# A change to a kernel

A Trainium2 kernel in Tile. Each change is traced through the code before it is run; then its result is given, and at the end why.

## The inputs

From the reference program:

~~~python
kernel_name = 'mk_prb_d2_jaxref_r8_1bbb47'
~~~

The reference program's inputs, by name, type and shape:

~~~text
L0_attn_x: float32 [2, 1024, 256]
L0_attn_Wq: float32 [256, 256]
L0_attn_bq: float32 [256]
L0_attn_Wk: float32 [256, 64]
L0_attn_bk: float32 [64]
L0_attn_Wv: float32 [256, 64]
L0_attn_bv: float32 [64]
L0_attn_Wo: float32 [256, 256]
L0_attn_bo: float32 [256]
L0_ffn_w_gating: float32 [2, 256, 1024]
L0_ffn_w_linear: float32 [1024, 256]
L1_attn_wq: float32 [256, 256]
L1_attn_wk: float32 [256, 256]
L1_attn_wv: float32 [256, 256]
L1_attn_wo: float32 [256, 256]
L1_attn_inv_freq: float32 [8]
L1_ffn_w_gate_up: float32 [2048, 256]
L1_ffn_w_proj: float32 [256, 1024]
~~~

## The kernel

This version passes the check below. Parts that the changes do not touch are left out, as marked.

~~~python
from contextlib import ExitStack
import concourse.bass as bass
import concourse.tile as tile
from concourse import mybir
from concourse.masks import make_identity
from concourse._compat import with_exitstack
F32 = mybir.dt.float32
BF = mybir.dt.bfloat16
I32 = mybir.dt.int32
U16 = mybir.dt.uint16
AF = mybir.ActivationFunctionType
ALU = mybir.AluOpType
AX = mybir.AxisListType
PSUM = bass.MemoryType.PSUM
P = 128
NB = 2
T = 1024
D = 256
NT = NB * T // P
HID = 1024
NHC = HID // P
NH0, KV0, HD0 = 32, 8, 8
MAIN = [(0, 0), (0, 1), (1, 0), (1, 1), (0, 2), (2, 0)]
REST = [(48, 1, 2), (56, 2, 1), (112, 2, 2)]
NMAIN = len(MAIN) * HD0
AUG = 120
ROWS = AUG + 3
NEG = -1e30
RATE = 540.0
LEAD = 20
LN_EPS = 1e-5
RMS_EPS = 2.0**-23
# ... lines 33 to 35 left out
def two_layers(ctx: ExitStack, tc: tile.TileContext, a: dict, out: bass.AP):
    nc = tc.nc
    cp = ctx.enter_context(tc.tile_pool(name="const", bufs=1))
    x_flat = a["x"].rearrange("b t d -> (b t) d")
    xs = []
    for i in range(NT):
        x_i = cp.tile([P, D], F32, tag=f"x{i}", name=f"x{i}")
        nc.sync.dma_start(out=x_i, in_=x_flat[i * P : (i + 1) * P, :])
        xs.append(x_i)
    xnT = [cp.tile([P, 2, 512], F32, tag=f"xnT{n}", name=f"xnT{n}") for n in range(4)]
    ident = cp.tile([P, P], F32, tag="ident", name="ident")
    make_identity(nc, ident)
    ident_bf = cp.tile([P, P], BF, tag="ident_bf", name="ident_bf")
    nc.vector.tensor_copy(ident_bf, ident)
    mask_q = cp.tile([P, P], BF, tag="mask_q", name="mask_q")
    mask_k = cp.tile([P, P], BF, tag="mask_k", name="mask_k")
    for m, sign in ((mask_q, 1), (mask_k, -1)):
        nc.gpsimd.memset(m, 0.0)
        nc.gpsimd.affine_select(
            out=m, in_=m, compare_op=ALU.is_ge, fill=NEG, base=0, pattern=[[-sign, P]], channel_multiplier=sign
        )
    groups = cp.tile([P, P], BF, tag="groups", name="groups")
# ... lines 58 to 60 left out
    ones = cp.tile([P, 1], F32, tag="ones", name="ones")
    nc.vector.memset(ones, 1.0)
    rope = cp.tile([P, 2, T], F32, tag="rope", name="rope")
    bo_bc = cp.tile([P, D], F32, tag="bo", name="bo_bc")
    bv_bc = cp.tile([P, 64], F32, tag="bv", name="bv_bc")
    bq = cp.tile([P, 2, 2], F32, tag="bq", name="bq")
    bk = cp.tile([64, 2], F32, tag="bk", name="bk")
    def load_small():
        nc.sync.dma_start(out=rope, in_=a["rope0"])
        nc.sync.dma_start(out=bo_bc, in_=a["bo"][None, :].to_broadcast([P, D]))
        nc.sync.dma_start(out=bv_bc, in_=a["bv"][None, :].to_broadcast([P, 64]))
        nc.sync.dma_start(out=bq, in_=a["bq"])
        nc.sync.dma_start(out=bk, in_=a["bk"])
    def load_weights(names):
        w = []
        for name in names:
            n = a[name].shape[1]
            t = cp.tile([P, 2, n], F32, tag=name, name=name)
            nc.sync.dma_start(out=t, in_=a[name].rearrange("(k p) n -> p k n", p=P))
            w.append(t)
        return w
    wgu = cp.tile([P, 2, 2 * HID], F32, tag="wgu", name="wgu")
    wp = cp.tile([P, NHC, D], F32, tag="wp", name="wp")
    def rsqrt(pool, src, n, eps, name):
        v = pool.tile([P, n], F32, tag="rs_v", name=f"rs_v{name}")
        s = pool.tile([P, n], F32, tag="rs_s", name=f"rs_s{name}")
        y = pool.tile([P, n], F32, tag="rs_y", name=f"rs_y{name}")
        nc.vector.tensor_scalar(v, src, eps, None, ALU.add)
        nc.scalar.activation(s, v, AF.Sqrt)
        nc.vector.reciprocal(y, s)
        nc.vector.tensor_mul(s, y, y)
        nc.vector.tensor_mul(s, s, v)
        nc.vector.tensor_scalar(s, s, -0.5, 1.5, ALU.mult, ALU.add)
        nc.vector.tensor_mul(y, y, s)
        return y
    def layernorm(L):
        with tc.tile_pool(name=f"ln{L}", bufs=3) as lp, tc.tile_pool(name=f"ln{L}ps", bufs=4, space=PSUM) as pp:
            for b in range(NB):
                mv = lp.tile([P, 8, 2], F32, tag="mv", name=f"mv{L}_{b}")
                for i in range(8):
                    st = lp.tile([P, 6], F32, tag="st", name=f"st{L}_{b}_{i}")
# ... lines 102 to 104 left out
                for c in range(2):
                    ps = [pp.tile([P, 512], F32, tag="t", name=f"lnt{L}_{b}_{c}_{k}") for k in range(2)]
                    for i in range(4):
                        n = 4 * c + i
                        xn = lp.tile([P, D], F32, tag="xn", name=f"xn{L}_{b}_{n}")
# ... lines 110 to 116 left out
    def e4m3(pool, dst, src, n, check, name):
        wide = src.dtype == F32
        e = pool.tile([P, n], I32 if wide else U16, tag="e4_e", name=f"e4e{name}")
# ... lines 120 to 124 left out
        s = pool.tile([P, n], F32, tag="e4_s", name=f"e4s{name}")
        nc.gpsimd.tensor_tensor(s, src, m, ALU.add)
        nc.vector.tensor_tensor(dst, s, m, ALU.subtract)
        if check:
            y = pool.tile([P, n], BF, tag="e4_y", name=f"e4y{name}")
            nc.vector.tensor_scalar(y, dst, E4_BIG, None, ALU.mult)
            nc.vector.scalar_tensor_tensor(dst, y, 0.0, dst, ALU.mult, ALU.add)
    def ffn0():
        with ExitStack() as es:
            wpool = es.enter_context(tc.tile_pool(name="f0w", bufs=1))
            pool = es.enter_context(tc.tile_pool(name="f0", bufs=2))
            ps_gu = es.enter_context(tc.tile_pool(name="f0gu", bufs=3, space=PSUM))
            ps_o = es.enter_context(tc.tile_pool(name="f0o", bufs=2, space=PSUM))
            wg = wpool.tile([P, 2, 2, HID], BF, tag="wg", name="wg")
            wl = wpool.tile([P, NHC, D], BF, tag="wl", name="wl")
            for g in range(2):
                for k in range(2):
                    st = pool.tile([P, HID], F32, tag="wst", name=f"wgst{g}{k}", bufs=3)
                    nc.gpsimd.dma_start(out=st, in_=a["w_gating"][g, k * P : (k + 1) * P, :])
                    e4m3(pool, wg[:, g, k, :], st, HID, True, f"wg{g}{k}")
            for h in range(2):
                st = pool.tile([P, HID], F32, tag="wst", name=f"wlst{h}", bufs=3)
# ... lines 147 to 151 left out
            for n in range(4):
                xq = pool.tile([P, 2, 512], BF, tag="xq", name=f"xq{n}")
# ... lines 154 to 156 left out
                act = pool.tile([P, NHC, 512], BF, tag="act", name=f"act{n}")
                for h2 in range(NHC // 2):
                    nm = f"{n}_{h2}"
                    y = []
                    for g in range(2):
                        ps = ps_gu.tile([P, 2, 512], F32, tag="gu", name=f"gu{nm}_{g}")
# ... lines 163 to 172 left out
                        yb = pool.tile([P, 1024], BF, tag=f"y{g}", name=f"y{nm}_{g}")
# ... lines 174 to 176 left out
                    w1 = pool.tile([P, 1024], BF, tag="w1", name=f"w1{nm}")
                    w2 = pool.tile([P, 1024], BF, tag="w2", name=f"w2{nm}")
# ... lines 179 to 195 left out
                for i in range(4):
                    po = ps_o.tile([P, D], F32, tag="o", name=f"f0o{n}_{i}")
# ... lines 198 to 205 left out
                    ob = pool.tile([P, D], BF, tag="ob", name=f"ob{n}_{i}")
# ... lines 207 to 210 left out
    def ternary(pool, psp, dst, src, name):
        w = pool.tile([P, 512], BF, tag="tw", name=f"tw{name}", bufs=1)
        nc.gpsimd.dma_start(out=w if len(src.shape) == 2 else w.rearrange("p (c d) -> p c d", d=D), in_=src)
        m = pool.tile([P, 512], BF, tag="tm", name=f"tm{name}", bufs=1)
        nc.vector.tensor_scalar(m.bitcast(U16), w.bitcast(U16), 0x7FFF, None, ALU.bitwise_and)
        ps = psp.tile([P, 512], F32, tag="t", name=f"tps{name}")
        nc.tensor.matmul(ps, groups, m, start=True, stop=True)
        s = pool.tile([P, 512], BF, tag="ts", name=f"ts{name}", bufs=1)
        nc.vector.tensor_scalar(s, ps, 1.0 / 64.0, TERN_MIN, ALU.mult, ALU.max)
        lo = pool.tile([P, 512], BF, tag="tl", name=f"tl{name}", bufs=1)
# ... lines 221 to 242 left out
    def rope_tables():
        f = cp.tile([P, 8], F32, tag="r_f", name="r_f")
        nc.sync.dma_start(out=f, in_=a["inv_freq"][None, :].to_broadcast([P, 8]))
        ti = cp.tile([P, 8], I32, tag="r_ti", name="r_ti")
        nc.gpsimd.iota(ti, pattern=[[P, 8]], base=0, channel_multiplier=1)
        t = cp.tile([P, 8], F32, tag="r_t", name="r_t")
        nc.vector.tensor_copy(t, ti)
        ang = cp.tile([P, 8, 8], F32, tag="r_ang", name="r_ang")
# ... lines 251 to 253 left out
        turns = cp.tile([P, 2, 64], F32, tag="r_turns", name="r_turns")
        r = cp.tile([P, 2, 64], F32, tag="r_r", name="r_r")
# ... lines 256 to 267 left out
        cs = cp.tile([P, 2, 8, 8], F32, tag="r_cs", name="r_cs")
        sc = cp.tile([P, 2, 8, 8], F32, tag="r_sc", name="r_sc")
# ... lines 270 to 273 left out
    def layer1(w, cs, sc):
        wqk, wv, wo = w
        NH, HD = 16, 16
        with ExitStack() as es:
            pool = es.enter_context(tc.tile_pool(name="l1", bufs=2))
            ps_gu = es.enter_context(tc.tile_pool(name="l1gu", bufs=2, space=PSUM))
            ps_m = es.enter_context(tc.tile_pool(name="l1m", bufs=4, space=PSUM))
            def attend(i, oT):
                n, c = divmod(i, 4)
                lhs = [xnT[n][:, k, c * P : (c + 1) * P] for k in range(2)]
                pqk = ps_m.tile([P, 512], F32, tag="m", name=f"pqk{i}")
                pv = ps_m.tile([P, D], F32, tag="m", name=f"pv{i}")
# ... lines 286 to 288 left out
                v = pool.tile([P, D], F32, tag="v", name=f"v1_{i}")
# ... lines 290 to 292 left out
                qk = pool.tile(shape, F32, tag="qk", name=f"qk{i}")
                qk2 = pool.tile(shape, F32, tag="qk2", name=f"qk2_{i}")
# ... lines 295 to 304 left out
                prod = pool.tile(cube, F32, tag="prod", name=f"prod{i}", bufs=3)
# ... lines 306 to 311 left out
                s = pool.tile([P, NH, NH], F32, tag="s", name=f"s1_{i}")
                nc.vector.tensor_reduce(s, prod, AX.X, ALU.add)
                m = pool.tile([P, NH], F32, tag="m1", name=f"m1_{i}")
# ... lines 315 to 317 left out
                z = pool.tile([P, NH], F32, tag="z1", name=f"z1_{i}")
# ... lines 319 to 321 left out
                prod2 = pool.tile(cube, F32, tag="prod", name=f"prod2_{i}", bufs=3)
# ... lines 323 to 328 left out
                o = pool.tile([P, NH, HD], F32, tag="o1", name=f"o1_{i}")
                nc.vector.tensor_reduce(o, prod2, AX.X, ALU.add)
                pt = ps_m.tile([P, 2, P], F32, tag="m", name=f"pt{i}")
# ... lines 332 to 336 left out
            def ffn(n):
                h = pool.tile([P, NHC, 512], F32, tag="h", name=f"h{n}")
                ss = pool.tile([P, 512], F32, tag="ss", name=f"ss{n}")
                for hc in range(NHC):
                    nm = f"{n}_{hc}"
                    ps = ps_gu.tile([P, 2, 512], F32, tag="gu", name=f"f1gu{nm}")
# ... lines 343 to 354 left out
                    if hc:
                        sq = pool.tile([P, 512], F32, tag="sq", name=f"sq{nm}")
# ... lines 357 to 359 left out
                pss = ps_m.tile([P, 4], F32, tag="m", name=f"pss{n}")
                for i in range(4):
                    nc.tensor.matmul(pss[:, i : i + 1], ss[:, i * P : (i + 1) * P], ones, start=True, stop=True)
                ms = pool.tile([P, 4], F32, tag="ms", name=f"ms{n}")
                nc.vector.tensor_scalar(ms, pss, 1.0 / HID, None, ALU.mult)
                inv = rsqrt(pool, ms, 4, RMS_EPS, f"f1_{n}")
                for i in range(4):
                    po = ps_m.tile([P, D], F32, tag="m", name=f"f1o{n}_{i}")
# ... lines 368 to 373 left out
            for n in range(4):
                oT = pool.tile([P, 2, 512], F32, tag="oT", name=f"oT{n}")
# ... lines 376 to 378 left out
                for i in range(4):
                    po = ps_m.tile([P, D], F32, tag="m", name=f"a1o{n}_{i}")
                    for k in range(2):
                        nc.tensor.matmul(
                            po, oT[:, k, i * P : (i + 1) * P], wo[:, k, :], start=(k == 0), stop=(k == 1)
                        )
                    t = 4 * n + i
                    nc.vector.tensor_add(xs[t], xs[t], po)
                    nc.sync.dma_start(out=out[t // 8, (t % 8) * P : (t % 8 + 1) * P, :], in_=xs[t])
    def attention0(w, side):
        wq, wk, wv, wo = w
        scale = 1.0 / HD0**0.5
        with ExitStack() as es:
            pool = es.enter_context(tc.tile_pool(name="a0", bufs=2))
            es.enter_context(tc.manual_schedule(engines={mybir.EngineType.PE}))
            dram = es.enter_context(tc.tile_pool(name="a0d", bufs=2, space=bass.MemoryType.DRAM))
            ps_s = es.enter_context(tc.tile_pool(name="a0s", bufs=2, space=PSUM))
            ps_t = es.enter_context(tc.tile_pool(name="a0t", bufs=3, space=PSUM))
            ps_acc = es.enter_context(tc.tile_pool(name="a0acc", bufs=1, space=PSUM))
            units = side(pool, ps_t)
            kst, vst, qst, scratch = {}, {}, {}, {}
            qbuf = []
            for n in range(3):
                q = pool.tile([ROWS, NH0, 256], BF, tag=f"qst{n}", name=f"qst{n}", bufs=1)
                nc.gpsimd.memset(q[:112], 0.0)
                qbuf.append(q)
            def split(y, n, np_, name):
                parts = pool.tile([P, 3, 512], BF, tag="parts", name=f"pt{name}")
                nc.scalar.copy(parts[:np_, 0, :n], y)
                r = pool.tile([P, 512], F32, tag="rest", name=f"rest{name}", bufs=1)
                nc.gpsimd.tensor_tensor(r[:np_, :n], y, parts[:np_, 0, :n], ALU.subtract)
                nc.scalar.copy(parts[:np_, 1, :n], r[:np_, :n])
                nc.gpsimd.tensor_tensor(parts[:np_, 2, :n], r[:np_, :n], parts[:np_, 1, :n], ALU.subtract)
                return parts
            def project(weights, lo, m, width, bias, b, c, name):
                ps = ps_s.tile([P, 2, 512], F32, tag="s", name=f"{name}p")
                for e in range(2):
                    for k in range(2):
                        nc.tensor.matmul(
                            ps[:m, e, :],
                            weights[:, k, e * width + lo : e * width + lo + m],
                            xnT[2 * b + c][:, k, :],
                            start=(k == 0),
                            stop=(k == 1),
                        )
                cs = slice(c * 512, (c + 1) * 512)
                y = []
                for e in range(2):
                    t = pool.tile([P, 512], F32, tag=f"y{e}", name=f"{name}y{e}", bufs=1)
                    nc.vector.scalar_tensor_tensor(
                        t[:m], ps[:m, e, :], bias[:, e : e + 1], rope[:m, e, cs], ALU.add, ALU.mult
                    )
                    y.append(t[:m])
                nc.gpsimd.tensor_tensor(y[0], y[0], y[1], ALU.add)
                return split(y[0], 512, m, name)
            def prepare_k(b, c):
                if b not in kst:
                    kst[b] = pool.tile([ROWS, KV0, T], BF, tag="kst", name=f"kst{b}")
                    nc.gpsimd.memset(kst[b][96:], 1.0)
                parts = project(wk, 0, 64, 64, bk, b, c, f"k{b}{c}")
                scr = dram.tile([3, 64, 512], BF, tag="kscr", name=f"kscr{b}{c}")
                nc.sync.dma_start(out=scr.rearrange("a p t -> p a t"), in_=parts[:64])
                rows = [(at + HD0 * n, ka) for n, (_, ka) in enumerate(MAIN) for at in (0, 64)]
                for lo, ka in rows + [(lo, ka) for lo, _, ka in REST]:
                    nc.sync.dma_start(
                        out=kst[b][lo : lo + HD0, :, c * 512 : (c + 1) * 512],
                        in_=scr[ka].rearrange("(h d) t -> d h t", d=HD0),
                    )
            def prepare_q(b, c):
                scr = dram.tile([3, 256, 512], BF, tag="qscr", name=f"qscr{b}{c}")
                for u in range(2):
                    parts = project(wq, u * P, P, 256, bq[:, :, u], b, c, f"q{b}{c}{u}")
                    nc.sync.dma_start(out=scr[:, u * P : (u + 1) * P, :].rearrange("a p t -> p a t"), in_=parts)
                scratch[b, c] = scr
            def load_q(b, c):
                scr = scratch[b, c // 2]
                q = qbuf[(4 * b + (3 - c if b else c)) % 3]
                qst[b, c] = q
                t = slice(c % 2 * 256, c % 2 * 256 + 256)
                for n, (qa, _) in enumerate(MAIN):
                    for e in range(2):
                        lo = 64 * e + HD0 * n
                        nc.sync.dma_start(
                            out=q[lo : lo + HD0].rearrange("p (s e) t -> p e s t", e=2)[:, e],
                            in_=scr[qa, :, t].rearrange("(s e d) t -> e d s t", e=2, d=HD0)[e],
                        )
                for lo, qa, _ in REST:
                    nc.sync.dma_start(
                        out=q[lo : lo + HD0], in_=scr[qa, :, t].rearrange("(h d) t -> d h t", d=HD0)
                    )
            def prepare_v(b):
                v = pool.tile([P, 8, KV0, HD0 + 1], F32, tag="v", name=f"v0_{b}")
                nc.gpsimd.memset(v, 1.0)
                vst[b] = v
                for kt in range(8):
                    ps = ps_t.tile([P, KV0, HD0], F32, tag="t", name=f"vp0_{b}_{kt}")
                    for k in range(2):
                        nc.tensor.matmul(
                            ps.rearrange("p g d -> p (g d)"),
                            xnT[2 * b + kt // 4][:, k, (kt % 4) * P : (kt % 4 + 1) * P],
                            wv[:, k, :],
                            start=(k == 0),
                            stop=(k == 1),
                        )
                    nc.vector.tensor_tensor(
                        v[:, kt, :, 0:HD0], ps, bv_bc.rearrange("p (g d) -> p g d", d=HD0), ALU.add
                    )
            slot = 0
            later = []
            def after(slots, f):
                later.append((slot + slots, f))
            def tick():
                nonlocal slot
                slot += 1
                due = [f for at, f in later if at <= slot]
                later[:] = [x for x in later if x[0] > slot]
                for f in due:
                    f()
            mx = {}
            def max_unit(b, i, pairs, lo, width, part, masked):
                if (b, i) not in mx:
                    mx[b, i] = pool.tile([P, 2, NH0], F32, tag="mx", name=f"mx{b}{i}", bufs=3)
                at = i % 2 * P
                n = len(pairs)
                sc = ps_s.tile([P, 2, 512], F32, tag="s", name=f"m{b}{i}_{pairs[0]}_{part}")
                four = masked and width == P
                if four:
                    for e in range(2):
                        nc.tensor.matmul(
                            sc[:, e, :].rearrange("p (h k) -> p h k", h=4),
                            ident_bf,
                            mask_q[:, None, :].to_broadcast([P, 4, P]),
                            start=True,
                            stop=False,
                        )
                for s, p in enumerate(pairs):
                    for e in range(2):
                        rows = slice(64 * e, 64 * e + NMAIN)
                        nc.tensor.matmul(
                            sc[:, e, s * width : (s + 1) * width],
                            qst[b, i // 2][rows, 2 * p + e, at : at + P],
                            kst[b][rows, p // 2, lo : lo + width],
                            start=not four,
                            stop=s == n - 1 if four else not masked,
                        )
                    if masked and not four:
                        for e in range(2):
                            nc.tensor.matmul(
                                sc[:, e, (s + 1) * width - P : (s + 1) * width],
                                ident_bf,
                                mask_q,
                                start=False,
                                stop=True,
                            )
                nc.vector.tensor_reduce(
                    mx[b, i][:, part, 2 * pairs[0] : 2 * (pairs[0] + n)].rearrange("p (s e) -> p e s", e=2),
                    sc[:, :, : n * width].rearrange("p e (s k) -> p e s k", s=n),
                    AX.X,
                    ALU.max,
                    negate=True,
                )
            def take_max(b, i):
                m = mx.pop((b, i))
                parts = pool.tile([P, 3, NH0], BF, tag="mparts", name=f"mp{b}{i}")
                r = pool.tile([P, NH0], F32, tag="mrest", name=f"mr{b}{i}")
                if i > 3:
                    nc.vector.tensor_tensor(m[:, 0], m[:, 0], m[:, 1], ALU.min)
                nc.vector.tensor_copy(parts[:, 0], m[:, 0])
                nc.vector.tensor_tensor(r, m[:, 0], parts[:, 0], ALU.subtract)
                nc.vector.tensor_copy(parts[:, 1], r)
                nc.vector.tensor_tensor(parts[:, 2], r, parts[:, 1], ALU.subtract)
                after(4, lambda: turn_max(b, i, parts))
            def turn_max(b, i, parts):
                ps = ps_t.tile([P, P], BF, tag="t", name=f"mt{b}{i}")
                nc.tensor.transpose(ps[: 3 * NH0], parts.rearrange("p a h -> p (a h)"), ident_bf)
                mt = pool.tile([3 * NH0, P], BF, tag="mt", name=f"mts{b}{i}")
                nc.vector.tensor_copy(mt, ps[: 3 * NH0])
                at = i % 2 * P
                scr = dram.tile([3 * NH0, P], BF, tag="mscr", name=f"mscr{b}{i}")
                nc.sync.dma_start(out=scr, in_=mt)
                nc.sync.dma_start(
                    out=qst[b, i // 2][AUG : AUG + 3, :, at : at + P], in_=scr.rearrange("(a h) t -> a h t", a=3)
                )
            def max_units(b, i):
                if i > 3:
                    for p in range(16):
                        yield 1024, lambda p=p: max_unit(b, i, [p], 0, 512, 1, False)
                lo = 512 * (i // 4)
                width = (i % 4 + 1) * P
                n = (4, 2, 1, 1)[i % 4]
                for p in range(0, 16, n):
                    yield 2 * n * width, lambda p=p: max_unit(b, i, list(range(p, p + n)), lo, width, 0, True)
                yield 0, lambda: take_max(b, i)
            def weigh(b, i, g, j):
                at = i % 2 * P
                sc = ps_t.tile([P, 512], F32, tag="t", name=f"s{b}{i}_{g}_{j}")
                nc.tensor.matmul(
                    sc,
                    kst[b][:, g, j * P : (j + 1) * P],
                    qst[b, i // 2][:, 4 * g : 4 * g + 4, at : at + P],
                    start=True,
                    stop=j < i,
                )
                if j == i:
                    nc.tensor.matmul(
                        sc, ident_bf, mask_k[:, None, :].to_broadcast([P, 4, P]), start=False, stop=True
                    )
                p = pool.tile([P, 512], F32, tag="p", name=f"p{b}{i}_{g}_{j}", bufs=7)
                nc.scalar.activation(p, sc, AF.Exp, scale=scale)
                return p
            out_rows = {}
            def gather(b, i, G, j, ps):
                for s in range(4):
                    nc.tensor.matmul(
                        acc[32 * s : 32 * s + HD0 + 1, :],
                        vst[b][:, j, 4 * G + s, :],
                        ps[s],
                        start=(j == 0),
                        stop=(j == i),
                    )
                if j == i:
                    o = pool.tile([P, 512], F32, tag="o", name=f"o{b}{i}{G}", bufs=1)
                    nc.scalar.copy(o, acc)
                    after(3, lambda: normalise(b, i, G, o))
            def normalise(b, i, G, o):
                ps = ps_t.tile([P, 4, 4, 32], F32, tag="t", name=f"ot{b}{i}{G}")
                for h in range(4):
                    nc.tensor.transpose(
                        ps[:, h].rearrange("p s c -> p (s c)"), o[:, h * P : (h + 1) * P], ident
                    )
                z = pool.tile([P, 4, 4, 1], F32, tag="z", name=f"z{b}{i}{G}")
                nc.vector.reciprocal(z, ps[:, :, :, HD0 : HD0 + 1])
                if G == 0:
                    out_rows[b, i] = pool.tile([P, D], F32, tag="att", name=f"att{b}{i}")
                to = out_rows[b, i][:, G * P : (G + 1) * P].rearrange("p (s h d) -> p h s d", s=4, h=4)
                nc.vector.tensor_tensor(to, ps[:, :, :, 0:HD0], z.to_broadcast([P, 4, 4, HD0]), ALU.mult)
                if G == 1:
                    after(5, lambda: turn_rows(b, i))
            def turn_rows(b, i):
                rows = out_rows.pop((b, i))
                ps = ps_t.tile([P, 2, P], F32, tag="t", name=f"at{b}{i}")
                for k in range(2):
                    nc.tensor.transpose(ps[:, k, :], rows[:, k * P : (k + 1) * P], ident)
                oT = pool.tile([P, 2, P], F32, tag="oT", name=f"oT0_{b}{i}")
                nc.vector.tensor_copy(oT, ps)
                after(4, lambda: output(b, i, oT))
            def output(b, i, oT):
                po = ps_t.tile([P, D], F32, tag="t", name=f"ao{b}{i}")
                for k in range(2):
                    nc.tensor.matmul(po, oT[:, k, :], wo[:, k, :], start=(k == 0), stop=(k == 1))
                x_i = xs[8 * b + i]
                nc.vector.tensor_add(x_i, x_i, po)
# ... lines 631 to 639 left out
            maxima = []
            for n, (b, i) in enumerate(order):
                for cost, unit in max_units(b, i):
                    maxima.append((n, cost, unit))
# ... lines 644 to 651 left out
            acc = ps_acc.tile([P, 512], F32, tag="acc", name="acc0")
            nc.vector.memset(acc, 0.0)
            at = 0
            credit = 0.0
            done_at = {}
            def advance():
                nonlocal at, credit
                n, cost, unit = maxima[at]
                for f in extra.pop(n, ()):
                    f()
                unit()
                at += 1
                credit -= cost
                if cost == 0:
                    done_at[n] = slot
                    if (u := next(units, None)) is not None:
                        u()
            def one_slot():
                nonlocal credit
                credit = min(credit + RATE, 2048.0)
                while at < len(maxima) and credit > 0 and order[maxima[at][0]] in loaded:
                    advance()
                tick()
            group, waiting = [], None
            loaded = {(0, i) for i in range(6)}
            for n, (b, i) in enumerate(order):
                if n in stacks:
                    lb, lc = stacks[n]
                    load_q(lb, lc)
                    loaded |= {(lb, 2 * lc), (lb, 2 * lc + 1)}
                while n not in done_at or slot < done_at[n] + LEAD:
                    one_slot()
                for G in range(2):
                    for j in range(i + 1):
                        for s in range(4):
                            one_slot()
                            group.append(weigh(b, i, 4 * G + s, j))
                            if s == 2 and waiting:
                                gather(*waiting)
                        waiting = (b, i, G, j, group)
                        group = []
            gather(*waiting)
            while later:
                tick()
            for unit in units:
                unit()
    load_small()
    w0 = load_weights(("wq0", "wk0", "wv0", "wo0"))
    layernorm(0)
    ffn0()
# ... lines 702 to 706 left out
def _bf(v):
    import ml_dtypes
    import numpy as np
    return float(np.float32(v).astype(ml_dtypes.bfloat16))
PI = 3.141592653589793
PI_DOWN = 3.1415925
ROUND = 1.5 * 2.0**23
TWO_PI = (6.28125, 0.0019350051879882812, 3.0199159819567e-07)
GELU_C0 = _bf((2.0 / PI) ** 0.5)
GELU_C1 = _bf(0.044715)
TERN_MIN = _bf(1e-8)
def _arrays(inputs):
    import numpy as np
    x = {k: np.asarray(v) for k, v in inputs.items()}
    f32 = np.float32
    def turned(v):
        return v.reshape(*v.shape[:-1], -1, 2)[..., ::-1].reshape(v.shape)
    freq = (f32(1.0) / f32(10000.0) ** (np.arange(0, 8, 2, dtype=f32) / f32(8))).astype(f32)
    ang = np.arange(T, dtype=f32)[None, :] * freq[(np.arange(P) % 8) // 2][:, None]
    sign = np.where(np.arange(P) % 2, f32(1), f32(-1))[:, None]
    rope0 = np.stack([np.cos(ang), sign * np.sin(ang)], 1).astype(f32)
    bq, bk = x["L0_attn_bq"], x["L0_attn_bk"]
    return {
        "x": x["L0_attn_x"],
        "rope0": rope0,
        "wq0": np.concatenate([x["L0_attn_Wq"], turned(x["L0_attn_Wq"])], 1),
        "wk0": np.concatenate([x["L0_attn_Wk"], turned(x["L0_attn_Wk"])], 1),
        "wv0": x["L0_attn_Wv"],
        "wo0": x["L0_attn_Wo"],
        "bq": np.stack([bq, turned(bq)]).reshape(2, 2, P).transpose(2, 0, 1),
        "bk": np.stack([bk, turned(bk)]).T,
        "bv": x["L0_attn_bv"],
        "bo": x["L0_attn_bo"],
        "w_gating": x["L0_ffn_w_gating"],
        "w_linear": x["L0_ffn_w_linear"],
        "wqk1": np.concatenate([x["L1_attn_wq"].T, x["L1_attn_wk"].T], 1),
        "wv1": x["L1_attn_wv"].T,
        "wo1": x["L1_attn_wo"].T,
# ... lines 745 to 748 left out
def kernel(**inputs):
# ... lines 750 to 754 left out
    for name, v in _arrays(inputs).items():
        v = _np.ascontiguousarray(v)
        arrays[f"in_{name}"] = v
        aps[name] = nc.dram_tensor(f"in_{name}", v.shape, mybir.dt.from_np(v.dtype), kind="ExternalInput").ap()
    out = nc.dram_tensor("out_0", (NB, T, D), F32, kind="ExternalOutput").ap()
# ... lines 760 to 764 left out
~~~

## The check

Each version is built for the chip and then run in the instruction-level simulator with its race detector on. The run must end, and the outputs must be finite and agree with the reference within bounds. A version can fail by a data race, a semaphore race, a deadlock, NaN or inf, wrong values, a read of memory that it has not written, or a refusal by the build. The simulator fills memory that was never written with NaN and refuses most reads of bytes that still belong to an earlier tile. Tile gives a tile its slot at its first write; tiles of one tag take their slots in the order in which the code first writes them, while other ready work may be reordered; a deadlock over slots is found when the kernel is built.

## Change 1, to the kernel above

~~~diff
--- before.py
+++ after.py
@@ -20,14 +20,14 @@
 HID = 1024
 NHC = HID // P
 NH0, KV0, HD0 = 32, 8, 8
-MAIN = [(0, 0), (0, 1), (1, 0), (1, 1), (0, 2), (2, 0)]
-REST = [(48, 1, 2), (56, 2, 1), (112, 2, 2)]
-NMAIN = len(MAIN) * HD0
-AUG = 120
-ROWS = AUG + 3
+MAIN = [(0, 0), (0, 1), (1, 0), (1, 1), (0, 2), (2, 0), (1, 2), (2, 1)]
+LAST = (2, 2)
+HALF = 64
+AUG = HD0
+EXTRA = AUG + 3
 NEG = -1e30
-RATE = 540.0
-LEAD = 20
+RATE = 1080.0
+LEAD = 10
 LN_EPS = 1e-5
 RMS_EPS = 2.0**-23
 E4_MIN = 2.0**-6
@@ -397,11 +397,6 @@
             ps_acc = es.enter_context(tc.tile_pool(name="a0acc", bufs=1, space=PSUM))
             units = side(pool, ps_t)
             kst, vst, qst, scratch = {}, {}, {}, {}
-            qbuf = []
-            for n in range(3):
-                q = pool.tile([ROWS, NH0, 256], BF, tag=f"qst{n}", name=f"qst{n}", bufs=1)
-                nc.gpsimd.memset(q[:112], 0.0)
-                qbuf.append(q)
             def split(y, n, np_, name):
                 parts = pool.tile([P, 3, 512], BF, tag="parts", name=f"pt{name}")
                 nc.scalar.copy(parts[:np_, 0, :n], y)
@@ -433,17 +428,20 @@
                 return split(y[0], 512, m, name)
             def prepare_k(b, c):
                 if b not in kst:
-                    kst[b] = pool.tile([ROWS, KV0, T], BF, tag="kst", name=f"kst{b}")
-                    nc.gpsimd.memset(kst[b][96:], 1.0)
+                    kst[b] = [
+                        pool.tile([P, KV0 // 2, T], BF, tag=f"k{n}", name=f"k{n}_{b}") for n in ("main", "last")
+                    ]
+                    nc.gpsimd.memset(kst[b][1], 1.0)
                 parts = project(wk, 0, 64, 64, bk, b, c, f"k{b}{c}")
                 scr = dram.tile([3, 64, 512], BF, tag="kscr", name=f"kscr{b}{c}")
                 nc.sync.dma_start(out=scr.rearrange("a p t -> p a t"), in_=parts[:64])
-                rows = [(at + HD0 * n, ka) for n, (_, ka) in enumerate(MAIN) for at in (0, 64)]
-                for lo, ka in rows + [(lo, ka) for lo, _, ka in REST]:
-                    nc.sync.dma_start(
-                        out=kst[b][lo : lo + HD0, :, c * 512 : (c + 1) * 512],
-                        in_=scr[ka].rearrange("(h d) t -> d h t", d=HD0),
-                    )
+                for e in range(2):
+                    for n, (_, ka) in enumerate(MAIN + [LAST]):
+                        lo = HALF * e + HD0 * (n % 8)
+                        nc.sync.dma_start(
+                            out=kst[b][n // 8][lo : lo + HD0, :, c * 512 : (c + 1) * 512],
+                            in_=scr[ka, 32 * e : 32 * e + 32].rearrange("(h d) t -> d h t", d=HD0),
+                        )
             def prepare_q(b, c):
                 scr = dram.tile([3, 256, 512], BF, tag="qscr", name=f"qscr{b}{c}")
                 for u in range(2):
@@ -452,20 +450,18 @@
                 scratch[b, c] = scr
             def load_q(b, c):
                 scr = scratch[b, c // 2]
-                q = qbuf[(4 * b + (3 - c if b else c)) % 3]
-                qst[b, c] = q
+                qst[b, c] = [
+                    pool.tile([P, NH0 // 2, 256], BF, tag=f"q{n}", name=f"q{n}_{b}{c}", bufs=3)
+                    for n in ("main", "last")
+                ]
                 t = slice(c % 2 * 256, c % 2 * 256 + 256)
-                for n, (qa, _) in enumerate(MAIN):
-                    for e in range(2):
-                        lo = 64 * e + HD0 * n
+                for e in range(2):
+                    for n, (qa, _) in enumerate(MAIN + [LAST]):
+                        lo = HALF * e + HD0 * (n % 8)
                         nc.sync.dma_start(
-                            out=q[lo : lo + HD0].rearrange("p (s e) t -> p e s t", e=2)[:, e],
-                            in_=scr[qa, :, t].rearrange("(s e d) t -> e d s t", e=2, d=HD0)[e],
-                        )
-                for lo, qa, _ in REST:
-                    nc.sync.dma_start(
-                        out=q[lo : lo + HD0], in_=scr[qa, :, t].rearrange("(h d) t -> d h t", d=HD0)
-                    )
+                            out=qst[b, c][n // 8][lo : lo + HD0],
+                            in_=scr[qa, P * e : P * e + P, t].rearrange("(h d) t -> d h t", d=HD0),
+                        )
             def prepare_v(b):
                 v = pool.tile([P, 8, KV0, HD0 + 1], F32, tag="v", name=f"v0_{b}")
                 nc.gpsimd.memset(v, 1.0)
@@ -494,60 +490,58 @@
                 later[:] = [x for x in later if x[0] > slot]
                 for f in due:
                     f()
+            def add_mask(out, mask, start, stop):
+                for t in range(2):
+                    for e in range(2):
+                        rows = slice(HALF * (e ^ t), HALF * (e ^ t) + HALF)
+                        rhs = mask[rows]
+                        if len(out[e].shape) == 3:
+                            rhs = rhs[:, None, :].to_broadcast([HALF, 4, P])
+                        nc.tensor.matmul(
+                            out[e], ident_bf[rows, :], rhs, start=start and t == 0, stop=stop and t == 1
+                        )
             mx = {}
             def max_unit(b, i, pairs, lo, width, part, masked):
                 if (b, i) not in mx:
-                    mx[b, i] = pool.tile([P, 2, NH0], F32, tag="mx", name=f"mx{b}{i}", bufs=3)
+                    mx[b, i] = pool.tile([P, 2, 2, NH0 // 2], F32, tag="mx", name=f"mx{b}{i}", bufs=3)
                 at = i % 2 * P
                 n = len(pairs)
                 sc = ps_s.tile([P, 2, 512], F32, tag="s", name=f"m{b}{i}_{pairs[0]}_{part}")
                 four = masked and width == P
                 if four:
-                    for e in range(2):
-                        nc.tensor.matmul(
-                            sc[:, e, :].rearrange("p (h k) -> p h k", h=4),
-                            ident_bf,
-                            mask_q[:, None, :].to_broadcast([P, 4, P]),
-                            start=True,
-                            stop=False,
-                        )
+                    add_mask([sc[:, e, :].rearrange("p (h k) -> p h k", h=4) for e in range(2)], mask_q, True, False)
                 for s, p in enumerate(pairs):
                     for e in range(2):
-                        rows = slice(64 * e, 64 * e + NMAIN)
+                        rows = slice(HALF * e, HALF * e + HALF)
                         nc.tensor.matmul(
                             sc[:, e, s * width : (s + 1) * width],
-                            qst[b, i // 2][rows, 2 * p + e, at : at + P],
-                            kst[b][rows, p // 2, lo : lo + width],
+                            qst[b, i // 2][0][rows, p, at : at + P],
+                            kst[b][0][rows, p // 4, lo : lo + width],
                             start=not four,
                             stop=s == n - 1 if four else not masked,
                         )
                     if masked and not four:
-                        for e in range(2):
-                            nc.tensor.matmul(
-                                sc[:, e, (s + 1) * width - P : (s + 1) * width],
-                                ident_bf,
-                                mask_q,
-                                start=False,
-                                stop=True,
-                            )
+                        end = (s + 1) * width
+                        add_mask([sc[:, e, end - P : end] for e in range(2)], mask_q, False, True)
                 nc.vector.tensor_reduce(
-                    mx[b, i][:, part, 2 * pairs[0] : 2 * (pairs[0] + n)].rearrange("p (s e) -> p e s", e=2),
+                    mx[b, i][:, part, :, pairs[0] : pairs[0] + n],
                     sc[:, :, : n * width].rearrange("p e (s k) -> p e s k", s=n),
                     AX.X,
                     ALU.max,
                     negate=True,
                 )
             def take_max(b, i):
-                m = mx.pop((b, i))
+                both = mx.pop((b, i))
+                m = both[:, 0].rearrange("p e n -> p (e n)")
                 parts = pool.tile([P, 3, NH0], BF, tag="mparts", name=f"mp{b}{i}")
                 r = pool.tile([P, NH0], F32, tag="mrest", name=f"mr{b}{i}")
                 if i > 3:
-                    nc.vector.tensor_tensor(m[:, 0], m[:, 0], m[:, 1], ALU.min)
-                nc.vector.tensor_copy(parts[:, 0], m[:, 0])
-                nc.vector.tensor_tensor(r, m[:, 0], parts[:, 0], ALU.subtract)
+                    nc.vector.tensor_tensor(both[:, 0], both[:, 0], both[:, 1], ALU.min)
+                nc.vector.tensor_copy(parts[:, 0], m)
+                nc.vector.tensor_tensor(r, m, parts[:, 0], ALU.subtract)
                 nc.vector.tensor_copy(parts[:, 1], r)
                 nc.vector.tensor_tensor(parts[:, 2], r, parts[:, 1], ALU.subtract)
-                after(4, lambda: turn_max(b, i, parts))
+                after(2, lambda: turn_max(b, i, parts))
             def turn_max(b, i, parts):
                 ps = ps_t.tile([P, P], BF, tag="t", name=f"mt{b}{i}")
                 nc.tensor.transpose(ps[: 3 * NH0], parts.rearrange("p a h -> p (a h)"), ident_bf)
@@ -556,9 +550,11 @@
                 at = i % 2 * P
                 scr = dram.tile([3 * NH0, P], BF, tag="mscr", name=f"mscr{b}{i}")
                 nc.sync.dma_start(out=scr, in_=mt)
-                nc.sync.dma_start(
-                    out=qst[b, i // 2][AUG : AUG + 3, :, at : at + P], in_=scr.rearrange("(a h) t -> a h t", a=3)
-                )
+                for e in range(2):
+                    nc.sync.dma_start(
+                        out=qst[b, i // 2][1][HALF * e + AUG : HALF * e + AUG + 3, :, at : at + P],
+                        in_=scr.rearrange("(a e n) t -> e a n t", a=3, e=2)[e],
+                    )
             def max_units(b, i):
                 if i > 3:
                     for p in range(16):
@@ -569,23 +565,27 @@
                 for p in range(0, 16, n):
                     yield 2 * n * width, lambda p=p: max_unit(b, i, list(range(p, p + n)), lo, width, 0, True)
                 yield 0, lambda: take_max(b, i)
-            def weigh(b, i, g, j):
+            def weigh(b, i, u, j):
                 at = i % 2 * P
-                sc = ps_t.tile([P, 512], F32, tag="t", name=f"s{b}{i}_{g}_{j}")
-                nc.tensor.matmul(
-                    sc,
-                    kst[b][:, g, j * P : (j + 1) * P],
-                    qst[b, i // 2][:, 4 * g : 4 * g + 4, at : at + P],
-                    start=True,
-                    stop=j < i,
-                )
+                sc = [ps_t.tile([P, 512], F32, tag="t", name=f"s{b}{i}_{2 * u + e}_{j}") for e in range(2)]
+                for n, height in enumerate((HALF, EXTRA)):
+                    for e in range(2):
+                        rows = slice(HALF * e, HALF * e + height)
+                        nc.tensor.matmul(
+                            sc[e],
+                            kst[b][n][rows, u, j * P : (j + 1) * P],
+                            qst[b, i // 2][n][rows, 4 * u : 4 * u + 4, at : at + P],
+                            start=n == 0,
+                            stop=n == 1 and j < i,
+                        )
                 if j == i:
-                    nc.tensor.matmul(
-                        sc, ident_bf, mask_k[:, None, :].to_broadcast([P, 4, P]), start=False, stop=True
-                    )
-                p = pool.tile([P, 512], F32, tag="p", name=f"p{b}{i}_{g}_{j}", bufs=7)
-                nc.scalar.activation(p, sc, AF.Exp, scale=scale)
-                return p
+                    add_mask([x.rearrange("p (h q) -> p h q", h=4) for x in sc], mask_k, False, True)
+                ps = []
+                for e in range(2):
+                    p = pool.tile([P, 512], F32, tag="p", name=f"p{b}{i}_{2 * u + e}_{j}", bufs=7)
+                    nc.scalar.activation(p, sc[e], AF.Exp, scale=scale)
+                    ps.append(p)
+                return ps
             out_rows = {}
             def gather(b, i, G, j, ps):
                 for s in range(4):
@@ -599,7 +599,7 @@
                 if j == i:
                     o = pool.tile([P, 512], F32, tag="o", name=f"o{b}{i}{G}", bufs=1)
                     nc.scalar.copy(o, acc)
-                    after(3, lambda: normalise(b, i, G, o))
+                    after(2, lambda: normalise(b, i, G, o))
             def normalise(b, i, G, o):
                 ps = ps_t.tile([P, 4, 4, 32], F32, tag="t", name=f"ot{b}{i}{G}")
                 for h in range(4):
@@ -613,7 +613,7 @@
                 to = out_rows[b, i][:, G * P : (G + 1) * P].rearrange("p (s h d) -> p h s d", s=4, h=4)
                 nc.vector.tensor_tensor(to, ps[:, :, :, 0:HD0], z.to_broadcast([P, 4, 4, HD0]), ALU.mult)
                 if G == 1:
-                    after(5, lambda: turn_rows(b, i))
+                    after(3, lambda: turn_rows(b, i))
             def turn_rows(b, i):
                 rows = out_rows.pop((b, i))
                 ps = ps_t.tile([P, 2, P], F32, tag="t", name=f"at{b}{i}")
@@ -621,7 +621,7 @@
                     nc.tensor.transpose(ps[:, k, :], rows[:, k * P : (k + 1) * P], ident)
                 oT = pool.tile([P, 2, P], F32, tag="oT", name=f"oT0_{b}{i}")
                 nc.vector.tensor_copy(oT, ps)
-                after(4, lambda: output(b, i, oT))
+                after(2, lambda: output(b, i, oT))
             def output(b, i, oT):
                 po = ps_t.tile([P, D], F32, tag="t", name=f"ao{b}{i}")
                 for k in range(2):
@@ -668,7 +668,7 @@
                         u()
             def one_slot():
                 nonlocal credit
-                credit = min(credit + RATE, 2048.0)
+                credit = min(credit + RATE, 2.0 * RATE)
                 while at < len(maxima) and credit > 0 and order[maxima[at][0]] in loaded:
                     advance()
                 tick()
@@ -683,11 +683,11 @@
                     one_slot()
                 for G in range(2):
                     for j in range(i + 1):
-                        for s in range(4):
+                        for u in range(2):
                             one_slot()
-                            group.append(weigh(b, i, 4 * G + s, j))
-                            if s == 2 and waiting:
+                            if u and waiting:
                                 gather(*waiting)
+                            group += weigh(b, i, 2 * G + u, j)
                         waiting = (b, i, G, j, group)
                         group = []
             gather(*waiting)
@@ -719,18 +719,22 @@
     import numpy as np
     x = {k: np.asarray(v) for k, v in inputs.items()}
     f32 = np.float32
+    def halves(v, n):
+        v = v.reshape(*v.shape[:-1], 4, 2, n * 8)
+        return np.moveaxis(v, -2, -3).reshape(*v.shape[:-3], 64 * n)
     def turned(v):
         return v.reshape(*v.shape[:-1], -1, 2)[..., ::-1].reshape(v.shape)
     freq = (f32(1.0) / f32(10000.0) ** (np.arange(0, 8, 2, dtype=f32) / f32(8))).astype(f32)
     ang = np.arange(T, dtype=f32)[None, :] * freq[(np.arange(P) % 8) // 2][:, None]
     sign = np.where(np.arange(P) % 2, f32(1), f32(-1))[:, None]
     rope0 = np.stack([np.cos(ang), sign * np.sin(ang)], 1).astype(f32)
-    bq, bk = x["L0_attn_bq"], x["L0_attn_bk"]
+    wq, bq = halves(x["L0_attn_Wq"], 4), halves(x["L0_attn_bq"], 4)
+    wk, bk = halves(x["L0_attn_Wk"], 1), halves(x["L0_attn_bk"], 1)
     return {
         "x": x["L0_attn_x"],
         "rope0": rope0,
-        "wq0": np.concatenate([x["L0_attn_Wq"], turned(x["L0_attn_Wq"])], 1),
-        "wk0": np.concatenate([x["L0_attn_Wk"], turned(x["L0_attn_Wk"])], 1),
+        "wq0": np.concatenate([wq, turned(wq)], 1),
+        "wk0": np.concatenate([wk, turned(wk)], 1),
         "wv0": x["L0_attn_Wv"],
         "wo0": x["L0_attn_Wo"],
         "bq": np.stack([bq, turned(bq)]).reshape(2, 2, P).transpose(2, 0, 1),
~~~

### Trace

1. The hunks, in order.
- Constants: MAIN has 8 pairs, LAST=(2,2), HALF=64, AUG=8, EXTRA=11, RATE=1080, LEAD=10.
- `qbuf` and its GpSimd memsets are removed.
- `prepare_k`: tags kmain and klast, [128,4,1024] bf16, bufs 2, a memset on klast, 18 DMAs.
- `load_q`: tags qmain and qlast, [128,16,256] bf16, bufs 3.
- `add_mask` is new: K=64 matmuls at rows 0 or 64 into `out[e]`.
- `max_unit`: mx is [P,2,2,16], rows are 64 high. `take_max` uses new views.
- `turn_max`: two DMAs into qlast rows 8..10 and 72..74.
- `weigh`: two `ps_t` tiles of tag "t", K=64 then K=11, two `p` tiles.
- The `after` delays are shortened, the credit cap is 2160, and the main loop runs u=0,1 with `gather` before `weigh`.
- `halves` permutes Wq, bq, Wk and bk on the host.

2. Do the heads still match? `halves(v,1)` reshapes 64 columns to (4,2,8) and moves the 2 in front, so column (e,u,d) holds kv head g=2u+e. With n=4, column (e,u,h,d) holds q head 4(2u+e)+h.
- `scr[ka, 32*e:32*e+32]` puts kv heads 2u+e at index u of half e.
- `scr[qa, P*e:P*e+P]` puts index p=4u+h in half e, so `p // 4` is the matching u.
- `weigh(2G+u)` returns g=4G+2u+e, so `group[s]` is g=4G+s, which `vst[b][:, j, 4*G+s, :]` reads.
- Rope depends on `% 8`, and whole 8-column blocks move.

The mapping holds.

3. Who writes the rows that are read? In kmain and qmain, n=0..7 with e=0,1 gives lo=0..56 and 64..120, all 128 rows. In klast the memset of 1.0 covers everything, and n=8 overwrites rows 0..7 and 64..71. In qlast, `load_q` writes rows 0..7 and 64..71, and `turn_max` writes 8..10 and 72..74 for columns `at:at+P`. `weigh` reads rows 0..10 and 64..74 for those columns. `turn_max` comes 2 ticks after `done_at[n]` and `weigh` at least 10 after. The transposed rows are (a, e, n), as `"(a e n) t -> e a n t"` expects. No unwritten byte is read, so the removed memsets are not missed.

4. Space. K was 2×16 KiB and is now 2 tags×2×8 KiB=32 KiB. Q was 3×16 KiB and is now 2×3×8 KiB=48 KiB. PSUM stays at 4+3+1=8 banks.

5. Slots of `p` (7). The waiting group holds 4 and u=0 takes 2, making 6. At u=1 `gather(*waiting)` is issued before the next 2, which frees 4. The peak is 6 of 7.

6. Slots of "t" (3). `weigh` takes two, and both are released by the `Exp` activations on ScalarE. Those need only `p` slots, which step 5 shows free. The third slot serves `normalise`, `turn_max` and the others. `o` has bufs 1. For i=0, where another tile follows, the gathers come at least two ticks apart. There the first sets `after(2)` at slot s, and the ticks s+1 and s+2 run `normalise` inside `one_slot()` before the next `gather` writes `o`. `att` (bufs 2) is popped 3 ticks after G=1's normalise. No slot cycle shows there.

7. Slots of qmain and qlast. `order` and `stacks` are in lines left out. The old index `(4*b + (3-c if b else c)) % 3` gives 0,1,2,0 for b=0 and 1,0,2,1 for b=1, c=3..0. That is not plain rotation unless the loads come in another order. With tags, each new tile takes whichever slot is released, and at most three were live before. The printed lines show no cycle.

8. Banks in the score matmuls. In `max_unit`, `sc[:, e, :]` is one 2 KiB bank per e, and e also selects rows 64e. In `weigh`, `sc[e]` is its own tile, and both its matmuls start at row 64e. Each bank is written from a single row tile by these lines.

9. Does `add_mask` compute the mask? The sum over both halves of `ident_bf[rows,:].T @ mask[rows]` is the whole mask. For `four`, t=0 has start=True and writes all 128 partitions × 512 columns, t=1 adds, and the scores add with `start=not four`=False. For i%4=1 (n=2, width 256), s=0 writes columns 0..255 with start=True, and its mask adds on 128..255. Then s=1 clears the bank's bits but leaves the data. The values are right if the writes are ordered.

10. Are they ordered? `rows = slice(HALF*(e^t), ...)` gives this sequence:
- t=0, e=0: bank 0, rows 0..63
- t=0, e=1: bank 1, rows 64..127
- t=1, e=0: bank 0, rows 64..127
- t=1, e=1: bank 1, rows 0..63

Bank 0 is written from row tile 0 and, two instructions later, from row tile 64, on the same 128 partitions and the same columns. The Trainium skill, page "TensorE: Matmul & The Clock Gate", says K<128 matmuls in distinct row groups run concurrently, with starts about 4 ns apart, even though they start and end in program order. The Trainium skill, page "PSUM — Partial Sum Buffer", says different row tiles must not access one bank at the same time, that software has to synchronise them, and that this raises a collision at 4 or more columns. These matmuls have 512 or 128 columns.

11. Does any line close it? Between two TensorE instructions Tile gives queue order only, which is not enough across these two row tiles in one bank. The inner loop over `e` only keeps adjacent instructions on different banks. The one matmul between the two bank-0 writes uses rows 64..127, so the third instruction follows it in that row group. Timing may therefore separate them, but no semaphore wait or drain stands between instruction 1 and instruction 3. In the old code the masks used the full 128-row `ident_bf`, so no bank was shared by two row tiles.

12. When is it met? The starting `loaded` set holds (0,0)..(0,5). Every `max_units` yields units with masked=True, so the first query tile reaches `add_mask`, through `four` at i%4=0 or through the `masked and not four` branch. `weigh` at j==i repeats the pattern on `sc[0]` and `sc[1]`. It occurs on every schedule.

13. Operand legality. Row starts are 0 and 64 for both operands, K=11 at partition 64 is on a 32-partition boundary, and outputs stay within 512 fp32 columns. The `tensor_reduce` output [P,2,n] matches input [P,2,n,width]. The printed lines give no certain ground for a refusal.

14. Weighing. Indexing, written bytes, space and slots close in steps 2 to 9. The fault left is the unsynchronised pair of writes to one bank from row tiles 0 and 64 in `add_mask`, met in the first masked unit. The build could refuse it or the interleave could be accepted, but the forecast is that it is reported as a PSUM bank conflict.

Verdict before the run: it fails with a data race (chance of passing: 33 in 100).

### Result

The version failed with a data race.

~~~text
PsumBankConflict: PSUM bank conflict (core 0): PE WRITE(m00_0_0_1456) and the earlier PE WRITE(m00_0_0_1456) both use PSUM bank 0, partitions 0-31, and nothing orders them: the earlier instruction is PE instruction #586 and engine PE is only synchronized with PE instructions through #580. PSUM collision: two Tensor Engine matmuls from different row tiles (stationary operands at SBUF partitions 0 and 64, tiling mode 64x128) write the same PSUM bank quadrant (partitions 0-127 and 0-127) without ordering. The PE array runs different row tiles of one tiling mode concurrently; on trn2 this is NRT error 1004 (PSUM_COLLISION) at 4 or more fp32 columns per matmul and silently wrong sums at 1-2 columns.
Prior Instruction I-1457 :  PE Matmult wait:S[DVE_49]>=353 out=[dt.float32@m00_0_0_1456_set:[[1024, 128], [1, 512]]] in=[dt.bfloat16@mask_q_101_set:[[128, 64], [0, 4], [1, 128]], dt.bfloat16@ident_bf_99_set:[[128, 64], [1, 128]]] start_tensor_calc=True stop_tensor_calc=False tile_size=(64, 128) tile_position=(0, 0) ldweights=False 
Current Instruction I-1459 :  PE Matmult out=[dt.float32@m00_0_0_1456_set:[[1024, 128], [1, 512]]] in=[dt.bfloat16@mask_q_101_set+8192:[[128, 64], [0, 4], [1, 128]], dt.bfloat16@ident_bf_99_set+8192:[[128, 64], [1, 128]]] start_tensor_calc=False stop_tensor_calc=False tile_size=(64, 128) tile_position=(64, 0) ldweights=False 
~~~

## Trying a fix

Steps 10 and 11 found this: I-1457 at tile_position (0, 0) is `t` = 0, `e` = 0, I-1459 at (64, 0) is `t` = 1, `e` = 0, in bank 0. One full-height matmul per bank takes the place of the two half-height writes, so the pair is gone; this also mends the call in `weigh`.

~~~diff
--- before.py
+++ after.py
@@ -492,13 +492,9 @@
                     f()
             def add_mask(out, mask, start, stop):
-                for t in range(2):
-                    for e in range(2):
-                        rows = slice(HALF * (e ^ t), HALF * (e ^ t) + HALF)
-                        rhs = mask[rows]
-                        if len(out[e].shape) == 3:
-                            rhs = rhs[:, None, :].to_broadcast([HALF, 4, P])
-                        nc.tensor.matmul(
-                            out[e], ident_bf[rows, :], rhs, start=start and t == 0, stop=stop and t == 1
-                        )
+                for e in range(2):
+                    rhs = mask
+                    if len(out[e].shape) == 3:
+                        rhs = mask[:, None, :].to_broadcast([P, 4, P])
+                    nc.tensor.matmul(out[e], ident_bf, rhs, start=start, stop=stop)
             mx = {}
             def max_unit(b, i, pairs, lo, width, part, masked):
~~~

Each mask becomes one 128-row matmul, as in the passing kernel, where `max_unit` already mixed it with 48-row score matmuls at partitions 0 and 64. Scores keep their 64-row halves, one per bank. No tile is added. The new risk is in `weigh`: the K=64 and K=11 matmuls share a bank and start partition but may differ in tiling mode, and slot reuse may hide a second fault. Passing is likely. Chance of passing: 83 in 100.

The patched version passed the check.

The patched version was not run on a chip. The run confirms that one 128-row matmul per bank clears the report, and that the K=64 and K=11 matmuls in `weigh`, which came with change 1 and not with the patch, bring no second one. The patch cures the fault rather than quieting the check: the two half-height writes to one bank are gone. It gives up the change's row tiling for the masks, so their matmuls can no longer overlap across row groups. The scores keep theirs.

## Why change 1 failed

The rule comes from the Trainium skill, page "PSUM — Partial Sum Buffer": different row tiles must not use one bank at the same time, and software has to order them. Before the change the masks used the full 128-row `ident_bf`, so no bank was shared by two row tiles of one tiling mode. By that page a chip raises error 1004 at this width where the two writes overlap (not run).

The trace in hindsight. Steps 10 to 12 decided it, down to the first masked unit. One statement in step 7 is false: for b=1, c=3..0 the old index gives 1,2,0,1 (1,0,2,1 is the order c=0..3), so loads in that order do continue a plain rotation after 0,1,2,0. The last sentence of step 11 is too wide: in the old code bank 1 took both the 128-row mask and the 48-row scores that start at partition 64, which are row tiles of different tiling modes. Neither statement bore on the verdict. Step 7 rested on the left-out `order` and `stacks`; the patch leaves those tags as they are and the patched version passed, so no slot cycle arose there. The doubts in steps 11 and 14 are settled for the simulator: the interleaved matmul is not accepted as ordering, and the build did not refuse the kernel.

To carry over. When a change splits a matmul into shorter row tiles, list for each PSUM bank and 32-partition quadrant the start partition and the tile height of every matmul that writes it. Two different row tiles of one tiling mode that write one bank quadrant need synchronisation between the writes; separate banks, or one full-height matmul as in the patch, avoid the pair; alternating banks in issue order does not provide that synchronisation.
